# Graph attention kernel: earlier adjacency prefetch, copies of the projected rows on the scalar engine, folding spread over the first group, and the risk test of the fast layer-0 path

A Trainium2 kernel in raw Bass, reviewed for correctness before it was run.

## The reference

~~~python
import numpy as np
import jax
import jax.numpy as jnp
def _softmax(x, axis=-1):
    return jax.nn.softmax(x, axis=axis)
def _gelu(x):
    return jax.nn.gelu(x, approximate=True)
def _silu(x):
    return jax.nn.silu(x)
def _sigmoid(x):
    return jax.nn.sigmoid(x)
def _layernorm(x, axis=-1, eps=1e-05):
    m = jnp.mean(x, axis=axis, keepdims=True)
    v = jnp.var(x, axis=axis, keepdims=True)
    return (x - m) / jnp.sqrt(v + eps)
def _scatter_add(tgt, idx, src, axis=0):
    return tgt.at[idx].add(src)
def _segment_sum(src, seg, n):
    return jax.ops.segment_sum(src, seg, n)
kernel_name = 'mk_adj_preln_d2_adj_r2_26a72e'
def setup_inputs(seed: int=0):
    np.random.seed(seed)
    _w = jnp.asarray
    def _rec_inputs():
        import jax
        import jax.numpy as jnp
        _gk = jax.random.key(seed)
        x = -0.000929 + 1 * jax.random.normal(jax.random.fold_in(_gk, 1), (8192, 128), jnp.float32)
        _a = jax.random.bernoulli(jax.random.fold_in(_gk, 2), 0.00195312, (8192, 8192))
        _a = jnp.logical_or(_a, jnp.swapaxes(_a, -1, -2))
        _a = jnp.logical_or(_a, jnp.eye(8192, dtype=bool))
        adj = _a.astype(jnp.int32)
        return (x, adj)
    x, adj = _rec_inputs()
    def _L0_gnn_setup():
        import jax, jax.numpy as jnp
        import numpy as np
        N = 4096
        IN = 128
        OUT = 128
        THR = 0.0001
        ALPHA = 0.2
        NEG = -1000000000.0
        key = jax.random.key(seed)
        k1, k2, k3, k4 = jax.random.split(key, 4)
        inp = jax.random.normal(k1, (N, IN), jnp.float32)
        W = jax.random.normal(k2, (IN, OUT), jnp.float32) * (1.414 * np.sqrt(2.0 / (IN + OUT)))
        a = jax.random.normal(k3, (2 * OUT, 1), jnp.float32) * (1.414 * np.sqrt(2.0 / (2 * OUT + 1)))
        adj = jax.random.randint(k4, (N, N), 0, 2, jnp.int32)
        return {'input': inp, 'W': W, 'a': a, 'adj': adj, 'M': N}
    _L0_gnn_all = _L0_gnn_setup()
    _L0_gnn_in = {k: v for k, v in _L0_gnn_all.items() if k in ('W', 'a')}
    del _L0_gnn_all
    def _L1_gnn_setup():
        import jax, jax.numpy as jnp
        import numpy as np
        ALPHA = 0.2
        NEG_INF = -9000000000000000.0
        key = jax.random.key(seed)
        k1, k2, k3, k4 = jax.random.split(key, 4)
        N, F_IN, F_OUT = (4096, 128, 128)
        h = jax.random.normal(k1, (N, F_IN), dtype=jnp.float32)
        adj = jax.random.randint(k2, (N, N), 0, 2, dtype=jnp.int32)
        W = jax.random.normal(k3, (F_IN, F_OUT), dtype=jnp.float32) * (1.414 / np.sqrt(F_IN))
        a = jax.random.normal(k4, (2 * F_OUT, 1), dtype=jnp.float32) * (1.414 / np.sqrt(2 * F_OUT))
        return {'h': h, 'adj': adj, 'W': W, 'a': a}
    _L1_gnn_all = _L1_gnn_setup()
    _L1_gnn_in = {k: v for k, v in _L1_gnn_all.items() if k in ('W', 'a')}
    del _L1_gnn_all
    return {'x': x, 'adj': adj, 'L0_gnn_W': _L0_gnn_in['W'], 'L0_gnn_a': _L0_gnn_in['a'], 'L1_gnn_W': _L1_gnn_in['W'], 'L1_gnn_a': _L1_gnn_in['a']}
def reference(x, adj, L0_gnn_W, L0_gnn_a, L1_gnn_W, L1_gnn_a):
    import jax
    import jax.numpy as jnp
    def _L0_gnn_ref(input, W, a, adj, M):
        import jax, jax.numpy as jnp
        import numpy as np
        N = 4096
        IN = 128
        OUT = 128
        THR = 0.0001
        ALPHA = 0.2
        NEG = -1000000000.0
        h = input @ W
        a_src = a[:OUT, 0]
        a_dst = a[OUT:, 0]
        e = jax.nn.leaky_relu((h[:M] @ a_src)[:, None] + (h @ a_dst)[None, :], negative_slope=ALPHA)
        valid = (adj[:M] > 0) & (h.sum(axis=1) != 0)[None, :]
        att = jax.nn.softmax(jnp.where(valid, e, NEG), axis=1)
        att = jnp.where(valid, att, 0.0)
        L = valid.sum(axis=1).astype(h.dtype)
        top = att.max(axis=1)
        attention = jnp.where(att >= THR, att, 0.0) * L[:, None]
        attention = jnp.where((top > THR)[:, None], attention, 0.0)
        h_prime = attention @ h
        return jax.nn.elu(h[:M] + h_prime)
    def _L1_gnn_ref(h, adj, W, a):
        import jax, jax.numpy as jnp
        import numpy as np
        ALPHA = 0.2
        NEG_INF = -9000000000000000.0
        Wh = h @ W
        F_out = W.shape[1]
        e_src = Wh @ a[:F_out, 0]
        e_dst = Wh @ a[F_out:, 0]
        e = jax.nn.leaky_relu(e_src[:, None] + e_dst[None, :], negative_slope=ALPHA)
        attention = jax.nn.softmax(jnp.where(adj > 0, e, NEG_INF), axis=1)
        h_prime = attention @ Wh
        return h_prime
    h = jnp.maximum(_layernorm(x, axis=-1), 0.0)
    x = x + _L0_gnn_ref(h, L0_gnn_W, L0_gnn_a, adj, 8192)
    h = jnp.maximum(_layernorm(x, axis=-1), 0.0)
    x = x + _L1_gnn_ref(h, adj, L1_gnn_W, L1_gnn_a)
    return x
_drawn_inputs = setup_inputs
def setup_inputs(seed=0):
    import zlib
    import numpy as np
    out = dict(_drawn_inputs(seed))
    spreads = {}
    factors = {'L1_gnn_a': 8.0}
    for name, (base, spread) in spreads.items():
        noise = np.random.default_rng([zlib.crc32(name.encode()), seed]).standard_normal(out[name].shape)
        drawn = base * np.exp(spread * noise) if base else spread * noise
        out[name] = jnp.asarray(drawn.astype(out[name].dtype))
    for name, factor in factors.items():
        out[name] = (out[name] * factor).astype(out[name].dtype)
    return out
~~~

## The kernel before

This version passed the check below.

Parts that the change does not touch are left out, as marked.

~~~python
from contextlib import ExitStack
import concourse.bass as bass
from concourse import mybir
ALU = mybir.AluOpType
ACT = mybir.ActivationFunctionType
AX = mybir.AxisListType
F32 = mybir.dt.float32
BF16 = mybir.dt.bfloat16
U8 = mybir.dt.uint8
I32 = mybir.dt.int32
N = 8192
F = 128
P = 128
T = N // P
FZ = F + 1
ALPHA = 0.2
THR = 1e-4
EPS = 1e-5
CH = 2048
NC = N // CH
SLOTS = 2
ADJS = 3
ACCS = 3
UJ = 8
U = T // UJ
UC = U // NC
Q = 16
QT = T // Q
QN = QT * P
UN = 6
LEAD = 4
LOOPS = (T - LEAD) // UN
G0 = 4
GI = G0 * P
NG = T // G0
G1 = 8
CB = CH // P
PAIRS = T // 2
RING = 4
CP = PAIRS // NC
FOLDS = 4
FAST_SPREAD = 85.0
SHIFT = 30.0
MARGIN = 0.01
SMALL = 1e-30
NEVER = 1e30
def kernel_program(nc, x, adj, W0, a0, W1, a1, out):
    ctx = ExitStack()
    def sb(name, shape, dt=F32):
        return ctx.enter_context(nc.sbuf_tensor(name, shape, dt))
    def ps(name, cols):
        return ctx.enter_context(nc.psum_tensor(name, [P, cols], F32))
    sems = {}
    def sem(name):
        if name not in sems:
            sems[name] = ctx.enter_context(nc.semaphore(name))
        return sems[name]
    with ctx:
        arena = sb("arena", [P, 5 * N])
        def part(start, size):
            return arena[:, start:start + size]
        d_row = part(0, N)
        r_row = part(N, N)
        row2 = r_row
        weights = [part((2 + i) * N, N) for i in range(SLOTS)]
        adj_buf = [part(4 * N + i * CH, CH).bitcast(I32) for i in range(ADJS)]
        wT = [part(4 * N + ADJS * CH + i * UJ * P, UJ * P) for i in range(2)]
        h_all = sb("h_all", [P, T, FZ])
# ... lines 69 to 106 left out
            return psum[:, i * 512:(i + banks) * 512]
        turn = [bank(0, 2), bank(2, 2)]
        acc = [bank(4 + i) for i in range(ACCS)]
        spare = bank(7)
        x_mid = nc.dram_tensor("x_mid", [N, F], F32, kind="Internal").ap()
        h_mid = nc.dram_tensor("h_mid", [N, F], F32, kind="Internal").ap()
        r_mid = nc.dram_tensor("r_mid", [1, N], F32, kind="Internal").ap()
        d_mid = nc.dram_tensor("d_mid", [1, N], F32, kind="Internal").ap()
        edgesT = nc.dram_tensor("edgesT", [NG * NC, P, CB * GI], U8, kind="Internal").ap()
        def constants():
            made = sem("constants_made")
            with nc.Block() as block:
                @block.gpsimd
                def _(pool):
                    nc.gpsimd.memset(ident[:], 0.0).then_inc(made, 1)
                    pool.wait_ge(made, 1)
                    nc.gpsimd.affine_select(out=ident[:], in_=ident[:], compare_op=ALU.not_equal, fill=1.0,
                                            base=0, pattern=[[-1, P]], channel_multiplier=1).then_inc(made, 1)
                    pool.wait_ge(made, 2)
# ... lines 126 to 130 left out
        def prepare(layer, x_in, W_in, a_in):
# ... lines 132 to 134 left out
            at = 4 * N
            hnT = [part(at + i * QN, QN) for i in range(2)]
            at += 2 * QN
            st = part(at, 6 * T).rearrange("p (t k) -> p t k", k=6)
            at += 6 * T
            mean, var, std, rstd, tmp, d_valid, invalid = [part(at + i * T, T) for i in range(7)]
            at += 7 * T
            W_ext = part(at, F + 3)
            at += F + 4
            WT = part(at, P)
# ... lines 145 to 192 left out
            TQ = T // 4
            with nc.Block() as block:
                @block.sync
                def _(sp):
                    sp.dma_start(W_ext[:, 0:F], W_in).then_inc(w_loaded, 16)
                    sp.dma_start(a_three[:, 0:1], a_in[0:F, :]).then_inc(w_loaded, 16)
                    sp.dma_start(a_three[:, 1:2], a_in[F:2 * F, :]).then_inc(w_loaded, 16)
                    for i in range(4):
                        c = slice(i * TQ, (i + 1) * TQ)
                        sp.dma_start(x_all[:, c, :], x_view[:, c, :]).then_inc(x_loaded[i], 16)
                    if first:
                        for q in range(Q):
                            wait(sp, h_kept, 2 * Q, 2 * (q + 1))
                            sp.dma_start(h_view[:, q * QT:(q + 1) * QT, :], h_all[:, q * QT:(q + 1) * QT, 0:F])\
                                .then_inc(h_stored, 16)
                    wait(sp, rows_ready, 2, 1)
                    sp.dma_start(d_mid.rearrange("o (t p) -> (o t) p", p=P), d_rows[0:T, :]).then_inc(rows_stored, 16)
                    wait(sp, rows_ready, 2, 2)
                    sp.dma_start(r_mid.rearrange("o (t p) -> (o t) p", p=P), r_rows[0:T, :]).then_inc(rows_stored, 16)
                    wait(sp, rows_stored, 32, 32)
                    if first:
                        sp.wait_ge(h_stored, 16 * Q)
                @block.vector
                def _(dve):
                    links = [0]
                    def link(ins):
                        links[0] += 1
                        ins.then_inc(chain, 1)
                        dve.wait_ge(chain, links[0])
                    def variance(i):
                        wait(dve, x_loaded[i], 16, 16)
                        c = slice(i * TQ, (i + 1) * TQ)
                        for t in range(i * TQ, (i + 1) * TQ):
                            last = nc.vector.bn_stats(st[:, t, :], x_all[:, t, :])
# ... lines 227 to 236 left out
                    def inverse(i):
                        c = slice(i * TQ, (i + 1) * TQ)
                        wait(dve, std_ready, 4, i + 1)
                        link(nc.vector.reciprocal(rstd[:, c], std[:, c]))
                        link(nc.vector.tensor_tensor(tmp[:, c], rstd[:, c], rstd[:, c], ALU.mult))
                        link(nc.vector.tensor_tensor(tmp[:, c], tmp[:, c], var[:, c], ALU.mult))
                        link(nc.vector.tensor_scalar(tmp[:, c], tmp[:, c], -0.5, 1.5, ALU.mult, ALU.add))
                        link(nc.vector.tensor_tensor(rstd[:, c], rstd[:, c], tmp[:, c], ALU.mult))
                    def normalise(q):
                        for t in range(q * QT, (q + 1) * QT):
                            last = nc.vector.tensor_scalar(hn[:, t, :], x_all[:, t, :], mean[:, t:t + 1],
                                                           rstd[:, t:t + 1], ALU.subtract, ALU.mult)
                        last.then_inc(hn_ready, 1)
                    def keep(q):
                        tiles = slice(q * QT, (q + 1) * QT)
                        wait(dve, h_done, Q, q + 1)
                        nc.vector.tensor_copy(h_all[:, tiles, 0:F], h_ps[q % 2][:, :, 0:F]).then_inc(h_kept, 1)
                        nc.vector.tensor_copy(sd_col[:, tiles, :], h_ps[q % 2][:, :, F:F + 3]).then_inc(h_kept, 1)
                    wait(dve, W_turned, 1, 1)
                    nc.vector.tensor_copy(WT, ps_a[:, 0:P]).then_inc(WT_ready, 1)
                    wait(dve, Wa_done, 1, 1)
                    nc.vector.tensor_copy(W_ext[:, F:F + 3], ps_b[:, 0:3]).then_inc(W_ext_ready, 1)
                    variance(0)
                    for i in range(4):
                        if i < 3:
                            variance(i + 1)
                        inverse(i)
                        for q in range(i * Q // 4, (i + 1) * Q // 4):
                            normalise(q)
                            if q >= 2:
                                keep(q - 2)
                    keep(Q - 2)
                    keep(Q - 1)
                    wait(dve, h_kept, 2 * Q, 2 * Q)
                    d = sd_col[:, :, 1]
                    nc.vector.tensor_reduce(extremes[:, 0:1], d, AX.X, ALU.max)
                    if first:
                        nc.vector.tensor_scalar(invalid, sd_col[:, :, 2], 0.0, None, ALU.is_equal)
                    else:
                        nc.vector.tensor_scalar(invalid, d, 0.0, None, ALU.mult)
                    link(nc.vector.tensor_reduce(extremes[:, 1:2], d, AX.X, ALU.min))
                    nc.vector.tensor_scalar(extremes[:, 1:2], extremes[:, 1:2], -1.0, None, ALU.mult)
# ... lines 279 to 291 left out
                    nc.vector.tensor_scalar(exp_bias[:, 1:2], top[:], ALPHA - 1.0, None, ALU.mult)
                    nc.vector.tensor_scalar(lin[:], sd_col[:, :, 0], top[:, 0:1], 0.0, ALU.add, ALU.max)\
                        .then_inc(lin_ready, 1)
                    link(nc.vector.tensor_tensor(flag[:, 0:1], top[:], low[:], ALU.subtract))
                    link(nc.vector.tensor_scalar(flag[:, 2:3], flag[:, 0:1], FAST_SPREAD, None, ALU.is_gt))
                    link(nc.vector.tensor_tensor(flag[:, 2:3], flag[:, 2:3], flag[:, 1:2], ALU.max))
                    if first:
# ... lines 299 to 311 left out
                            .then_inc(mean_ready, 1)
                        dve.wait_ge(mean_done, 1)
                        nc.vector.tensor_copy(mean_row[:], hn_ps[0][:, 0:F])
                @block.scalar
                def _(act):
                    def deviation(i):
                        c = slice(i * TQ, (i + 1) * TQ)
                        wait(act, var_ready, 4, i + 1)
                        nc.scalar.activation(std[:, c], var[:, c], ACT.Sqrt).then_inc(std_ready, 1)
                    deviation(0)
                    for q in range(Q):
                        if q % (Q // 4) == 0 and q // (Q // 4) < 3:
                            deviation(q // (Q // 4) + 1)
                        wait(act, hn_turned, Q, q + 1)
                        if q >= 2:
                            wait(act, h_done, Q, q - 1)
                        nc.scalar.activation(hnT[q % 2], hn_ps[q % 2], ACT.Relu, accum_out=hn_sums[:, q:q + 1])\
                            .then_inc(hnT_ready, 1)
                    wait(act, lin_ready, 1, 1)
                    nc.scalar.activation(r_col[:], lin[:], ACT.Exp, scale=ALPHA - 1.0).then_inc(r_ready, 1)
                    nc.scalar.activation(D_col[:], sd_col[:, :, 1], ACT.Exp, scale=ALPHA, bias=exp_bias[:, 0:1])
                    nc.scalar.activation(rho_col[:], sd_col[:, :, 1], ACT.Exp, scale=1.0 - ALPHA, bias=exp_bias[:, 1:2])
                    nc.scalar.activation(low_exp[:, 0:1], low[:], ACT.Exp, scale=ALPHA, bias=exp_bias[:, 0:1])
                    nc.scalar.activation(low_exp[:, 1:2], low[:], ACT.Exp, scale=1.0 - ALPHA, bias=exp_bias[:, 1:2])
                @block.tensor
                def _(pe):
                    def turn_hn(q):
                        wait(pe, hn_ready, Q, q + 1)
                        if q >= 2:
                            wait(pe, hnT_ready, Q, q - 1)
                        for i in range(QT):
                            last = nc.tensor.transpose(hn_ps[q % 2][:, i * P:(i + 1) * P], hn[:, q * QT + i, :], ident[:])
                        last.then_inc(hn_turned, 1)
                    def products(q):
                        wait(pe, hnT_ready, Q, q + 1)
                        if q >= 2:
                            wait(pe, h_kept, 2 * Q, 2 * (q - 1))
                        for i in range(QT):
                            last = nc.tensor.matmul(h_ps[q % 2][:, i, :], hnT[q % 2][:, i * P:(i + 1) * P],
                                                    W_ext, start=True, stop=True)
                        last.then_inc(h_done, 1)
                    wait(pe, w_loaded, 48, 48)
                    nc.tensor.transpose(ps_a[:, 0:P], W_ext[:, 0:F], ident[:]).then_inc(W_turned, 1)
# ... lines 355 to 376 left out
        def general_path(layer, x_in, x_to):
# ... lines 378 to 381 left out
            LK = 2 * NC
# ... lines 383 to 404 left out
            SHIFT_LINKS = 4
            TILE_LINKS = SHIFT_LINKS + (3 if first else 1)
            FINISH_LINKS = 3
            RES = 32 if first else 16
# ... lines 409 to 427 left out
            def wait_adj(eng, it, st, i):
                no = st * LK + i
                eng.wait_ge(adj_loaded[no % ADJS], it * (UN * LK // ADJS * 16) + (no // ADJS + 1) * 16)
            def wait_slot(eng, it, st, c):
                wait(eng, turned, it, U, (st - SLOTS) * U + (c + 1) * UC if st >= SLOTS else 0)
# ... lines 433 to 436 left out
            def sync_rows(sp):
                def step(it, st):
                    for i in range(LK):
                        if runs(st, 0):
                            no = st * LK + i
                            wait(sp, adj_used, it, LK, no - ADJS + 1)
                            sp.dma_start(adj_buf[no % ADJS], adj_view[it * UN + st, :, i % NC, :])\
                                .then_inc(adj_loaded[no % ADJS], 16)
                        if i == 2 and runs(st, 3):
                            b = (st - 3) % ACCS
# ... lines 447 to 455 left out
                if first:
                    sp.dma_start(h_all[:, :, 0:F], h_mid.rearrange("(t p) f -> p t f", p=P)).then_inc(h_restored, 16)
                steps(sp, step)
                for b in range(ACCS):
                    sp.wait_ge(stored[b], 16 * len(range(b, T, ACCS)))
            def scalar_rows(act):
                def move_unit(it, st, u):
                    if runs(st, 1):
                        wait(act, turned, it, U, (st - 1) * U + u + 1)
                        wait(act, summed, it, U, (st - 1) * U + u - 1)
                        nc.scalar.activation(wT[u % 2], turn[u % 2], ACT.Identity)\
                            .then_inc(by_act, 1)
                def step(it, st):
                    for c in range(NC):
                        for u in range(c * UC, (c + 1) * UC):
                            move_unit(it, st, u)
                        if first and c == 1 and runs(st, 2):
                            wait(act, acc_read, it, 1, st - 1)
                            wait(act, rest_link, it, 2, (st - 3) * 2 + 1)
                            nc.scalar.activation(y_exp[:], y[:], ACT.Relu, scale=-1.0).then_inc(y_neg_ready, 1)
                            wait(act, y_neg_ready, it, 1, st - 1)
                            nc.scalar.activation(y_exp[:], y_exp[:], ACT.Exp, scale=-1.0).then_inc(y_exp_ready, 1)
                    if runs(st, 0):
                        wait(act, m_ready, it, 1, st + 1)
                        for c in range(NC):
                            w = weights[st % SLOTS][:, chunk(c)]
                            wait(act, lrelu_done, it, NC, st * NC + c + 1)
                            nc.scalar.activation(w, w, ACT.Exp, bias=neg_m[:, st % SLOTS:st % SLOTS + 1])\
                                .then_inc(e_ready, 1)
# ... lines 485 to 518 left out
            def vector_rows(dve):
# ... lines 520 to 526 left out
                def probe(it, st, c):
# ... lines 528 to 530 left out
                    nc.vector.scalar_tensor_tensor(w, adj_buf[(st * LK + c) % ADJS], 0.0, row2[:, chunk(c)],
                                                   ALU.is_gt, ALU.mult).then_inc(adj_used, 1)
                    wait(dve, adj_used, it, LK, st * LK + c + 1)
                    nc.vector.tensor_reduce(v_part[:, c:c + 1], w, AX.X, ALU.max).then_inc(probe_link, 1)
# ... lines 535 to 612 left out
                def step(it, st):
# ... lines 614 to 616 left out
                    if makes:
# ... lines 618 to 625 left out
                        if first:
                            for c in range(NC):
                                threshold(it, st, c)
                    if first and finishes:
                        finish_elu(it, st)
                dve.wait_ge(d_loaded, 16)
# ... lines 632 to 638 left out
        def groups_of(eng, groups, group):
# ... lines 640 to 644 left out
            group(0, groups - 2)
            group(0, groups - 1)
        def acc_tile(group, tiles, k):
            first_bank = (4 if tiles == G0 else 0) + group % 2 * (tiles // 2)
            b = bank(first_bank + k // 2)
            return b[:, k % 2 * 256:k % 2 * 256 + FZ]
        def load_r(sp, r_loaded):
            sp.dma_start(r_row[:, 0:G1 * P], r_mid[:, 0:G1 * P].partition_broadcast(P)).then_inc(r_loaded[0], 16)
            sp.dma_start(r_row[:, G1 * P:N], r_mid[:, G1 * P:N].partition_broadcast(P)).then_inc(r_loaded[1], 16)
        def fold(h_folded):
            D = D_col[:].rearrange("p (t o) -> p t o", o=1)
            nc.vector.tensor_copy(h_all[:, :, F:FZ], D)
            for i in range(FOLDS):
                c = slice(i * T // FOLDS, (i + 1) * T // FOLDS)
                nc.vector.tensor_tensor(h_all[:, c, 0:F], h_all[:, c, 0:F], D[:, c].to_broadcast([P, T // FOLDS, F]),
                                        ALU.mult).then_inc(h_folded, 1)
        def fast_path_0(x_in, x_to):
            n = "f0_"
            h_folded = sem(n + "h_folded")
            r_loaded = [sem(n + f"r_loaded{i}") for i in range(2)]
            adj_loaded = [sem(n + f"adj_loaded{i}") for i in range(G0)]
            masked = sem(n + "masked")
            counted = sem(n + "counted")
            turned = sem(n + "turned")
            formed = sem(n + "formed")
            copied = sem(n + "copied")
            summed = sem(n + "summed")
            edges_stored = [sem(n + f"edges_stored{i}") for i in range(2)]
            counts_read = sem(n + "counts_read")
            acc_read = sem(n + "acc_read")
            y_neg_ready = sem(n + "y_neg_ready")
            y_exp_ready = sem(n + "y_exp_ready")
            res_loaded = sem(n + "res_loaded")
            out_ready = sem(n + "out_ready")
            stored = sem(n + "stored")
            chain = sem(n + "finish_chain")
            LINKS = 7
            assert G0 * CH <= N
            adj_in = [part(i * CH, CH).bitcast(I32) for i in range(G0)]
            at = 2 * N
            edges = [part(at + i * GI * CB // 2, GI * CB // 2).bitcast(BF16).rearrange("p (t c) -> p t c", t=G0)
                     for i in range(2)]
            at += GI * CB
            wTs = [part(at + i * 2 * GI, 2 * GI) for i in range(RING)]
            at += RING * 2 * GI
            edge_out = [part(at + i * CB * GI // 4, CB * GI // 4).bitcast(U8) for i in range(2)]
            at += CB * GI // 2
            copies = part(at, CH // 2).bitcast(BF16)
            at += CH // 2
            cnt = [part(at + i * G0 * NC, G0 * NC).rearrange("p (t c) -> p t c", c=NC) for i in range(2)]
            at += 2 * G0 * NC
            ne, zs, fl = [part(at + i * G0, G0) for i in range(3)]
            at += 3 * G0
            xr, hr, yy, ye, xo = [part(at + i * GI, GI) for i in range(5)]
            at += 5 * GI
            assert at <= 5 * N
            edge_ps = [bank(i).bitcast(BF16) for i in range(RING)]
            x_view = x_in.rearrange("(g t p) f -> g p t f", p=P, t=G0)
            h_view = h_mid.rearrange("(g t p) f -> g p t f", p=P, t=G0)
            out_view = x_to.rearrange("(g t p) f -> g p t f", p=P, t=G0)
            adj_view = adj.rearrange("(t p) (c n) -> t p c n", p=P, n=CH)
            def sync_rows(sp):
                def group(it, g):
                    for c in range(NC):
                        for k in range(G0):
                            u = g * NC + c
                            wait_in(sp, masked, it, NC * G0, (u - 1) * G0 + k + 1)
                            sp.dma_start(adj_in[k], adj_view[it * (2 * G0) + (g * G0 + k), :, c, :])\
                                .then_inc(adj_loaded[k], 16)
                        if g * NC + c >= 2:
                            store_edges(it, g, c - 2)
                        if c == 2:
                            if g >= 1:
                                wait_in(sp, out_ready, it, 1, g)
                                sp.dma_start(out_view[it * 2 + (g - 1)], xo.rearrange("p (t f) -> p t f", t=G0))\
                                    .then_inc(stored, 16)
                            sp.dma_start(xr.rearrange("p (t f) -> p t f", t=G0), x_view[it * 2 + g])\
                                .then_inc(res_loaded, 16)
                            sp.dma_start(hr.rearrange("p (t f) -> p t f", t=G0), h_view[it * 2 + g])\
                                .then_inc(res_loaded, 16)
                def store_edges(it, g, c):
                    if c < 0:
                        g, c = g - 1, c + NC
                    wait_in(sp, copied, it, PAIRS, g * PAIRS + (c + 1) * CP)
                    sp.dma_start(edgesT[it * (2 * NC) + (g * NC + c)], edge_out[c % 2]).then_inc(edges_stored[c % 2], 16)
                load_r(sp, r_loaded)
# ... lines 731 to 736 left out
                for i in range(2):
                    sp.wait_ge(edges_stored[i], 16 * NG * NC // 2)
            def scalar_rows(act):
                def count(it, g, c, k):
                    if c >= NC:
# ... lines 742 to 744 left out
                    u = g * NC + c
                    wait_in(act, masked, it, NC * G0, u * G0 + k + 1)
                    wait_in(act, counted, it, NC * G0, u * G0 + k)
                    if c == 0 and k == 0:
                        wait_in(act, counts_read, it, 1, g - 1)
                    nc.scalar.activation(copies, edges[c % 2][:, k, :], ACT.Identity,
                                         accum_out=cnt[g % 2][:, k, c:c + 1]).then_inc(counted, 1)
                def group(it, g):
                    for p in range(PAIRS):
                        c, q = p // CP, p % CP
                        m = g * PAIRS + p
                        wait_in(act, formed, it, 2 * PAIRS, 2 * (m + 1))
                        if q == 0 and g * NC + c >= 2:
                            act.wait_ge(edges_stored[c % 2], it * (NC * 16) + (g * NC + c) // 2 * 16)
                        nc.scalar.activation(edge_out[c % 2][:, q * 2 * GI:(q + 1) * 2 * GI], edge_ps[m % RING],
                                             ACT.Identity).then_inc(copied, 1)
                        if q < G0:
                            count(it, g, c + 1, q)
                        if p == 9 and g >= 1:
                            elu(it, g - 1)
                def elu(it, g):
                    wait_in(act, acc_read, it, 1, g + 1)
                    nc.scalar.activation(ye, yy, ACT.Relu, scale=-1.0).then_inc(y_neg_ready, 1)
                    wait_in(act, y_neg_ready, it, 1, g + 1)
                    nc.scalar.activation(ye, ye, ACT.Exp, scale=-1.0).then_inc(y_exp_ready, 1)
                for k in range(G0):
# ... lines 771 to 773 left out
            def tensor_rows(pe):
                def turn_pair(it, g, p):
# ... lines 776 to 781 left out
                    if q == 0:
                        wait_in(pe, masked, it, NC * G0, (g * NC + c + 1) * G0)
                    wait_in(pe, copied, it, PAIRS, m - RING + 1)
                    for b in range(2):
                        for k in range(G0):
# ... lines 787 to 790 left out
                def sum_pair(it, g, p):
# ... lines 792 to 794 left out
                    for b in range(2):
                        j = 2 * p + b
                        if g == 0 and j % (T // FOLDS) == 0:
                            pe.wait_ge(h_folded, j // (T // FOLDS) + 1)
                        wait_in(pe, formed, it, 2 * PAIRS, m * 2 + b + 1)
                        for k in range(G0):
                            last = nc.tensor.matmul(acc_tile(g, G0, k), wTs[m % RING][:, b * GI + k * P:b * GI + (k + 1) * P],
                                                    h_all[:, j, :], start=(j == 0 and k % 2 == 0), stop=(j == T - 1),
                                                    skip_group_check=True)
                    last.then_inc(summed, 1)
                def group(it, g):
                    for p in range(PAIRS):
                        turn_pair(it, g, p + 2)
                        sum_pair(it, g, p)
                turn_pair(0, 0, 0)
                turn_pair(0, 0, 1)
                groups_of(pe, NG, group)
            def vector_rows(dve):
                def mark(it, g, c, k):
                    if c >= NC:
                        g, c = g + 1, c - NC
                    if g >= NG:
                        return
                    u = g * NC + c
                    dve.wait_ge(adj_loaded[k], it * (2 * NC * 16) + (u + 1) * 16)
                    wait_in(dve, turned, it, PAIRS, (u - 1) * CP)
                    wait_in(dve, counted, it, NC * G0, (u - 2) * G0 + k + 1)
                    nc.vector.tensor_scalar(edges[c % 2][:, k, :], adj_in[k], 0.0, None, ALU.is_gt).then_inc(masked, 1)
                def form(it, g, p):
                    m = g * PAIRS + p
                    wait_in(dve, turned, it, PAIRS, m + 1)
                    wait_in(dve, summed, it, PAIRS, m - RING + 1)
                    for b in range(2):
                        nc.vector.scalar_tensor_tensor(wTs[m % RING][:, b * GI:(b + 1) * GI],
# ... lines 829 to 835 left out
                def finish(it, g):
                    four = bass.ds(it * (2 * G0) + g * G0, G0)
                    wait_in(dve, summed, it, PAIRS, (g + 1) * PAIRS)
                    wait_in(dve, counted, it, NC * G0, (g + 1) * NC * G0)
                    nc.vector.tensor_reduce(ne, cnt[g % 2], AX.X, ALU.add).then_inc(counts_read, 1)
                    for k in range(G0):
                        last = nc.vector.tensor_copy(zs[:, k:k + 1], acc_tile(g, G0, k)[:, F:FZ])
                    link(last, it, g, 1)
                    link(nc.vector.tensor_scalar(fl, r_col[:, four], low_exp[:, 1:2], low_exp[:, 0:1],
                                                 ALU.max, ALU.mult), it, g, 2)
                    nc.vector.scalar_tensor_tensor(at_risk[:, four], zs, THR * 1000.0, fl, ALU.mult, ALU.is_gt)
                    link(nc.vector.tensor_scalar(zs, zs, SMALL, None, ALU.max), it, g, 3)
                    link(nc.vector.reciprocal(zs, zs), it, g, 4)
                    wait_in(dve, counts_read, it, 1, g + 1)
                    link(nc.vector.tensor_tensor(zs, zs, ne, ALU.mult), it, g, 5)
                    dve.wait_ge(res_loaded, it * 64 + (g + 1) * 32)
                    for k in range(G0):
                        cols = slice(k * F, (k + 1) * F)
                        last = nc.vector.scalar_tensor_tensor(yy[:, cols], acc_tile(g, G0, k)[:, 0:F], zs[:, k:k + 1],
                                                              hr[:, cols], ALU.mult, ALU.add)
                    last.then_inc(acc_read, 1)
# ... lines 857 to 860 left out
                    if g >= 1:
                        dve.wait_ge(stored, it * 32 + g * 16)
                    nc.vector.tensor_tensor(xo, ye, xr, ALU.add).then_inc(out_ready, 1)
                def group(it, g):
                    if g == 1:
                        dve.wait_ge(r_loaded[1], 16)
                    for p in range(PAIRS):
                        c, q = p // CP, p % CP
                        form(it, g, p)
                        if q < G0:
                            mark(it, g, c + 1, q)
                        if p == 5 and g >= 1:
                            finish(it, g - 1)
                        if p == 11 and g >= 1:
                            finish_elu(it, g - 1)
                for k in range(G0):
                    mark(0, 0, 0, k)
                fold(h_folded)
                dve.wait_ge(r_loaded[0], 16)
                groups_of(dve, NG, group)
                finish(0, NG - 1)
                finish_elu(0, NG - 1)
                dve.wait_ge(out_ready, NG)
                nc.vector.tensor_reduce(flag[:, 0:1], at_risk[:], AX.X, ALU.max)
            return sync_rows, scalar_rows, tensor_rows, vector_rows
        def weigh_risk():
            ready, counted = sem("risk_counted"), sem("risk_flagged")
            with nc.Block() as block:
# ... lines 889 to 892 left out
                def _(dve):
                    dve.wait_ge(ready, 1)
                    nc.vector.tensor_scalar(flag[:, 1:2], spare[:, 0:1], 0.0, None, ALU.is_gt).then_inc(counted, 1)
                    dve.wait_ge(counted, 1)
                    nc.vector.tensor_tensor(path_f[:, 0:1], edges_kept[:], flag[:, 1:2], ALU.max).then_inc(counted, 1)
                    dve.wait_ge(counted, 2)
                    nc.vector.tensor_copy(path[:, 0:1], path_f[:, 0:1])
        def fast_path_1(x_in, x_to):
# ... lines 901 to 913 left out
            LINKS = 5
# ... lines 915 to 927 left out
            def sync_rows(sp):
# ... lines 929 to 946 left out
                sp.wait_ge(stored, 16 * NG1)
            def scalar_rows(act):
                pass
            def tensor_rows(pe):
                def group(it, g):
                    for j in range(T):
# ... lines 953 to 955 left out
                        if g == 0 and j % (T // FOLDS) == 0:
                            pe.wait_ge(h_folded, j // (T // FOLDS) + 1)
                        wait_in(pe, formed, it, T, m + 1)
                        for k in range(G1):
# ... lines 960 to 964 left out
            def vector_rows(dve):
# ... lines 966 to 980 left out
                def finish(it, g):
# ... lines 982 to 984 left out
                    link(last, it, g, 1)
                    link(nc.vector.tensor_scalar(em, zs, 0.0, None, ALU.is_le), it, g, 2)
                    link(nc.vector.tensor_scalar(zs, zs, SMALL, None, ALU.max), it, g, 3)
                    link(nc.vector.reciprocal(zs, zs), it, g, 4)
                    dve.wait_ge(res_loaded, it * 32 + (g + 1) * 16)
                    for k in range(G1):
                        cols = slice(k * F, (k + 1) * F)
                        last = nc.vector.scalar_tensor_tensor(xr[:, cols], mean_row[:], em[:, k:k + 1], xr[:, cols],
                                                              ALU.mult, ALU.add)
# ... lines 994 to 996 left out
                    for k in range(G1):
                        cols = slice(k * F, (k + 1) * F)
                        last = nc.vector.scalar_tensor_tensor(xo[:, cols], acc_tile(g, G1, k)[:, 0:F], zs[:, k:k + 1],
                                                              xr[:, cols], ALU.mult, ALU.add)
                    last.then_inc(acc_read, 1)
                    wait_in(dve, acc_read, it, 1, g + 1)
                    nc.vector.tensor_copy(em[:, 0:1], zs[:, 0:1]).then_inc(out_ready, 1)
                def group(it, g):
                    if g == 1:
                        dve.wait_ge(r_loaded[1], 16)
                    for j in range(T):
                        form(it, g, j)
                        if j == 3 and g >= 1:
                            finish(it, g - 1)
                fold(h_folded)
                dve.wait_ge(r_loaded[0], 16)
                groups_of(dve, NG1, group)
                finish(0, NG1 - 1)
            return sync_rows, scalar_rows, tensor_rows, vector_rows
        def run_paths(layer, fast, general):
            def unless_flagged(eng, which):
                flagged = eng.value_load(path[0:1, layer:layer + 1], min_val=0, max_val=1)
                with eng.If(flagged < 1):
                    fast[which](eng)
# ... lines 1021 to 1024 left out
            for choose in (unless_flagged, if_flagged):
                if choose is if_flagged and layer == 0:
                    weigh_risk()
                with nc.Block() as block:
# ... lines 1029 to 1031 left out
                    @block.scalar
                    def _(act):
                        choose(act, 1)
                    @block.tensor
                    def _(pe):
# ... lines 1037 to 1045 left out
_INS = ['x', 'adj', 'L0_gnn_W', 'L0_gnn_a', 'L1_gnn_W', 'L1_gnn_a']
_OUTS = [((8192, 128), 'float32')]
def kernel(**inputs):
# ... lines 1049 to 1054 left out
    for name in _INS:
        a = _np.ascontiguousarray(inputs[name])
        arrays[f"in_{name}_dram"] = a
        args.append(nc.dram_tensor(f"in_{name}_dram", a.shape, _mybir.dt.from_np(a.dtype), kind="ExternalInput").ap())
    for i, (shape, dtype) in enumerate(_OUTS):
        dt = _mybir.dt.from_np(_np.dtype(dtype))
        args.append(nc.dram_tensor(f"out_{i}_dram", shape, dt, kind="ExternalOutput").ap())
# ... lines 1062 to 1066 left out
~~~

## The change

The change shortens the start of both layers. The first four adjacency chunks are loaded during `prepare`, so the layer-0 fast path finds them in SBUF. The PSUM copies of `h` and of the score columns move from the vector engine to the scalar engine, and scaling `h_all` by `D` is cut into eight pieces interleaved with the first group's work. The risk factor becomes `THR * 1.001`, so the risk test calls for the general path only where an attention weight could really fall below the threshold.

~~~diff
--- before.py
+++ after.py
@@ -37,9 +37,9 @@
 CB = CH // P
 PAIRS = T // 2
 RING = 4
 CP = PAIRS // NC
-FOLDS = 4
+FOLDS = 8
 FAST_SPREAD = 85.0
 SHIFT = 30.0
 MARGIN = 0.01
 SMALL = 1e-30
@@ -112,8 +112,12 @@
         h_mid = nc.dram_tensor("h_mid", [N, F], F32, kind="Internal").ap()
         r_mid = nc.dram_tensor("r_mid", [1, N], F32, kind="Internal").ap()
         d_mid = nc.dram_tensor("d_mid", [1, N], F32, kind="Internal").ap()
         edgesT = nc.dram_tensor("edgesT", [NG * NC, P, CB * GI], U8, kind="Internal").ap()
+        assert G0 * CH <= N
+        adj_in = [part(i * CH, CH).bitcast(I32) for i in range(G0)]
+        adj_in_loaded = [sem(f"adj_in_loaded{i}") for i in range(G0)]
+        adj_view = adj.rearrange("(t p) (c n) -> t p c n", p=P, n=CH)
         def constants():
             made = sem("constants_made")
             with nc.Block() as block:
                 @block.gpsimd
@@ -200,8 +204,10 @@
                     for i in range(4):
                         c = slice(i * TQ, (i + 1) * TQ)
                         sp.dma_start(x_all[:, c, :], x_view[:, c, :]).then_inc(x_loaded[i], 16)
                     if first:
+                        for k in range(G0):
+                            sp.dma_start(adj_in[k], adj_view[k, :, 0, :]).then_inc(adj_in_loaded[k], 16)
                         for q in range(Q):
                             wait(sp, h_kept, 2 * Q, 2 * (q + 1))
                             sp.dma_start(h_view[:, q * QT:(q + 1) * QT, :], h_all[:, q * QT:(q + 1) * QT, 0:F])\
                                 .then_inc(h_stored, 16)
@@ -211,8 +217,10 @@
                     sp.dma_start(r_mid.rearrange("o (t p) -> (o t) p", p=P), r_rows[0:T, :]).then_inc(rows_stored, 16)
                     wait(sp, rows_stored, 32, 32)
                     if first:
                         sp.wait_ge(h_stored, 16 * Q)
+                        for k in range(G0):
+                            sp.wait_ge(adj_in_loaded[k], 16)
                 @block.vector
                 def _(dve):
                     links = [0]
                     def link(ins):
@@ -246,13 +254,8 @@
                         for t in range(q * QT, (q + 1) * QT):
                             last = nc.vector.tensor_scalar(hn[:, t, :], x_all[:, t, :], mean[:, t:t + 1],
                                                            rstd[:, t:t + 1], ALU.subtract, ALU.mult)
                         last.then_inc(hn_ready, 1)
-                    def keep(q):
-                        tiles = slice(q * QT, (q + 1) * QT)
-                        wait(dve, h_done, Q, q + 1)
-                        nc.vector.tensor_copy(h_all[:, tiles, 0:F], h_ps[q % 2][:, :, 0:F]).then_inc(h_kept, 1)
-                        nc.vector.tensor_copy(sd_col[:, tiles, :], h_ps[q % 2][:, :, F:F + 3]).then_inc(h_kept, 1)
                     wait(dve, W_turned, 1, 1)
                     nc.vector.tensor_copy(WT, ps_a[:, 0:P]).then_inc(WT_ready, 1)
                     wait(dve, Wa_done, 1, 1)
                     nc.vector.tensor_copy(W_ext[:, F:F + 3], ps_b[:, 0:3]).then_inc(W_ext_ready, 1)
@@ -262,12 +265,8 @@
                             variance(i + 1)
                         inverse(i)
                         for q in range(i * Q // 4, (i + 1) * Q // 4):
                             normalise(q)
-                            if q >= 2:
-                                keep(q - 2)
-                    keep(Q - 2)
-                    keep(Q - 1)
                     wait(dve, h_kept, 2 * Q, 2 * Q)
                     d = sd_col[:, :, 1]
                     nc.vector.tensor_reduce(extremes[:, 0:1], d, AX.X, ALU.max)
                     if first:
@@ -317,17 +316,25 @@
                     def deviation(i):
                         c = slice(i * TQ, (i + 1) * TQ)
                         wait(act, var_ready, 4, i + 1)
                         nc.scalar.activation(std[:, c], var[:, c], ACT.Sqrt).then_inc(std_ready, 1)
+                    def keep(q):
+                        tiles = slice(q * QT, (q + 1) * QT)
+                        wait(act, h_done, Q, q + 1)
+                        nc.scalar.activation(h_all[:, tiles, 0:F], h_ps[q % 2][:, :, 0:F], ACT.Identity)\
+                            .then_inc(h_kept, 1)
+                        nc.scalar.activation(sd_col[:, tiles, :], h_ps[q % 2][:, :, F:F + 3], ACT.Identity)\
+                            .then_inc(h_kept, 1)
                     deviation(0)
                     for q in range(Q):
                         if q % (Q // 4) == 0 and q // (Q // 4) < 3:
                             deviation(q // (Q // 4) + 1)
                         wait(act, hn_turned, Q, q + 1)
-                        if q >= 2:
-                            wait(act, h_done, Q, q - 1)
                         nc.scalar.activation(hnT[q % 2], hn_ps[q % 2], ACT.Relu, accum_out=hn_sums[:, q:q + 1])\
                             .then_inc(hnT_ready, 1)
+                        if q >= 1:
+                            keep(q - 1)
+                    keep(Q - 1)
                     wait(act, lin_ready, 1, 1)
                     nc.scalar.activation(r_col[:], lin[:], ACT.Exp, scale=ALPHA - 1.0).then_inc(r_ready, 1)
                     nc.scalar.activation(D_col[:], sd_col[:, :, 1], ACT.Exp, scale=ALPHA, bias=exp_bias[:, 0:1])
                     nc.scalar.activation(rho_col[:], sd_col[:, :, 1], ACT.Exp, scale=1.0 - ALPHA, bias=exp_bias[:, 1:2])
@@ -650,20 +657,19 @@
             return b[:, k % 2 * 256:k % 2 * 256 + FZ]
         def load_r(sp, r_loaded):
             sp.dma_start(r_row[:, 0:G1 * P], r_mid[:, 0:G1 * P].partition_broadcast(P)).then_inc(r_loaded[0], 16)
             sp.dma_start(r_row[:, G1 * P:N], r_mid[:, G1 * P:N].partition_broadcast(P)).then_inc(r_loaded[1], 16)
-        def fold(h_folded):
+        def fold(h_folded, i):
             D = D_col[:].rearrange("p (t o) -> p t o", o=1)
-            nc.vector.tensor_copy(h_all[:, :, F:FZ], D)
-            for i in range(FOLDS):
-                c = slice(i * T // FOLDS, (i + 1) * T // FOLDS)
-                nc.vector.tensor_tensor(h_all[:, c, 0:F], h_all[:, c, 0:F], D[:, c].to_broadcast([P, T // FOLDS, F]),
-                                        ALU.mult).then_inc(h_folded, 1)
+            if i == 0:
+                nc.vector.tensor_copy(h_all[:, :, F:FZ], D)
+            c = slice(i * T // FOLDS, (i + 1) * T // FOLDS)
+            nc.vector.tensor_tensor(h_all[:, c, 0:F], h_all[:, c, 0:F], D[:, c].to_broadcast([P, T // FOLDS, F]),
+                                    ALU.mult).then_inc(h_folded, 1)
         def fast_path_0(x_in, x_to):
             n = "f0_"
             h_folded = sem(n + "h_folded")
             r_loaded = [sem(n + f"r_loaded{i}") for i in range(2)]
-            adj_loaded = [sem(n + f"adj_loaded{i}") for i in range(G0)]
             masked = sem(n + "masked")
             counted = sem(n + "counted")
             turned = sem(n + "turned")
             formed = sem(n + "formed")
@@ -678,10 +684,8 @@
             out_ready = sem(n + "out_ready")
             stored = sem(n + "stored")
             chain = sem(n + "finish_chain")
             LINKS = 7
-            assert G0 * CH <= N
-            adj_in = [part(i * CH, CH).bitcast(I32) for i in range(G0)]
             at = 2 * N
             edges = [part(at + i * GI * CB // 2, GI * CB // 2).bitcast(BF16).rearrange("p (t c) -> p t c", t=G0)
                      for i in range(2)]
             at += GI * CB
@@ -701,17 +705,18 @@
             edge_ps = [bank(i).bitcast(BF16) for i in range(RING)]
             x_view = x_in.rearrange("(g t p) f -> g p t f", p=P, t=G0)
             h_view = h_mid.rearrange("(g t p) f -> g p t f", p=P, t=G0)
             out_view = x_to.rearrange("(g t p) f -> g p t f", p=P, t=G0)
-            adj_view = adj.rearrange("(t p) (c n) -> t p c n", p=P, n=CH)
             def sync_rows(sp):
                 def group(it, g):
                     for c in range(NC):
                         for k in range(G0):
+                            if g == 0 and c == 0:
+                                continue
                             u = g * NC + c
                             wait_in(sp, masked, it, NC * G0, (u - 1) * G0 + k + 1)
                             sp.dma_start(adj_in[k], adj_view[it * (2 * G0) + (g * G0 + k), :, c, :])\
-                                .then_inc(adj_loaded[k], 16)
+                                .then_inc(adj_in_loaded[k], 16)
                         if g * NC + c >= 2:
                             store_edges(it, g, c - 2)
                         if c == 2:
                             if g >= 1:
@@ -815,9 +820,9 @@
                         g, c = g + 1, c - NC
                     if g >= NG:
                         return
                     u = g * NC + c
-                    dve.wait_ge(adj_loaded[k], it * (2 * NC * 16) + (u + 1) * 16)
+                    dve.wait_ge(adj_in_loaded[k], it * (2 * NC * 16) + (u + 1) * 16)
                     wait_in(dve, turned, it, PAIRS, (u - 1) * CP)
                     wait_in(dve, counted, it, NC * G0, (u - 2) * G0 + k + 1)
                     nc.vector.tensor_scalar(edges[c % 2][:, k, :], adj_in[k], 0.0, None, ALU.is_gt).then_inc(masked, 1)
                 def form(it, g, p):
@@ -842,9 +847,9 @@
                         last = nc.vector.tensor_copy(zs[:, k:k + 1], acc_tile(g, G0, k)[:, F:FZ])
                     link(last, it, g, 1)
                     link(nc.vector.tensor_scalar(fl, r_col[:, four], low_exp[:, 1:2], low_exp[:, 0:1],
                                                  ALU.max, ALU.mult), it, g, 2)
-                    nc.vector.scalar_tensor_tensor(at_risk[:, four], zs, THR * 1000.0, fl, ALU.mult, ALU.is_gt)
+                    nc.vector.scalar_tensor_tensor(at_risk[:, four], zs, THR * 1.001, fl, ALU.mult, ALU.is_gt)
                     link(nc.vector.tensor_scalar(zs, zs, SMALL, None, ALU.max), it, g, 3)
                     link(nc.vector.reciprocal(zs, zs), it, g, 4)
                     wait_in(dve, counts_read, it, 1, g + 1)
                     link(nc.vector.tensor_tensor(zs, zs, ne, ALU.mult), it, g, 5)
@@ -866,17 +871,19 @@
                         dve.wait_ge(r_loaded[1], 16)
                     for p in range(PAIRS):
                         c, q = p // CP, p % CP
                         form(it, g, p)
+                        if g == 0 and p % (PAIRS // FOLDS) == 0 and p < PAIRS - PAIRS // FOLDS:
+                            fold(h_folded, p // (PAIRS // FOLDS) + 1)
                         if q < G0:
                             mark(it, g, c + 1, q)
                         if p == 5 and g >= 1:
                             finish(it, g - 1)
                         if p == 11 and g >= 1:
                             finish_elu(it, g - 1)
+                fold(h_folded, 0)
                 for k in range(G0):
                     mark(0, 0, 0, k)
-                fold(h_folded)
                 dve.wait_ge(r_loaded[0], 16)
                 groups_of(dve, NG, group)
                 finish(0, NG - 1)
                 finish_elu(0, NG - 1)
@@ -1005,11 +1012,13 @@
                     if g == 1:
                         dve.wait_ge(r_loaded[1], 16)
                     for j in range(T):
                         form(it, g, j)
+                        if g == 0 and j % (T // FOLDS) == 0 and j < T - T // FOLDS:
+                            fold(h_folded, j // (T // FOLDS) + 1)
                         if j == 3 and g >= 1:
                             finish(it, g - 1)
-                fold(h_folded)
+                fold(h_folded, 0)
                 dve.wait_ge(r_loaded[0], 16)
                 groups_of(dve, NG1, group)
                 finish(0, NG1 - 1)
             return sync_rows, scalar_rows, tensor_rows, vector_rows
~~~

## The check

The check is the build for the chip, then a run in the instruction-level simulator with its race detector on. The run must end, and the outputs must be finite and agree with the reference within bounds. The ways it can end:

A. it passes
B. a data race: two accesses to the same memory (SBUF, PSUM or DRAM) that nothing orders, a PSUM bank conflict among them
C. a semaphore race: a wait that different increments can meet, or an increment or clear that is not ordered with a wait and can change what the wait sees
D. deadlock or hang: instructions wait on each other for ever, whether the build finds the cycle, the simulator stops, or the run times out
E. NaN or inf turns up in an output or on the way
F. wrong values: finite, but they differ from the reference by more than the check allows
G. a read of memory that was never written or still holds another tile's data, or an access out of bounds
H. the build refuses the kernel: no space, an operand or instruction that the hardware rules do not allow, or a check of the builder such as low-precision accumulation
I. the chip stops the program with an error

## The review, before the run

**`keep` on ScalarE.**
- PE reuse of `h_ps[q % 2]` still waits for `h_kept` at `2 * (q - 1)`, which is both copies of `keep(q - 2)`.
- The removed wait protected `hnT[q % 2]` from `products(q - 2)`. Trip q-1 now ends with `keep(q - 2)`, whose `wait(act, h_done, Q, q + 1)` demands q-1, the same count as before, ahead of the Relu of trip q.
- `h_kept` still gets 32 increments per layer from one engine. SP waits for `2 * (q + 1)` and VectorE for `2 * Q` before reading `sd_col`.
- ScalarE later reads `sd_col`, which it wrote itself. That read follows `lin_ready`, which VectorE raises after its `h_kept` wait.
- Deadlock: `inverse(3)` needs `deviation(3)`, issued at q = 8. That needs `keep(6)`, hence `products(6)` and turns up to about 8. `normalise(8)` precedes `inverse(3)` in VectorE order, so there is no cycle.
- PSUM: one ScalarE instruction over two banks is already used on `turn[u % 2]`. Identity in fp32 preserves the values, so the zero test on column 2 is unaffected.

**Adjacency prefetch.**
- Each `adj_in_loaded[k]` gets 16 in `prepare`, and the fast path skips only `g == 0 and c == 0`. Chunk u therefore still brings the count to `(u + 1) * 16`, which is what `mark` waits for.
- The chunk for u = 1 waits for `masked` at k+1, after the first chunk has been read.
- `groups_of` ends with groups 14 and 15 at `it = 0`. The `g >= 1` tests on finishing imply that g = 0 is traced only once, outside the runtime loop.
- SP waits for all four loads before `prepare` ends, so the general path can reuse the region as `d_row`.
- Region: four chunks of 2048 fill exactly `part(0, N)`. The definitions of `x_all` and `hn` are among the omitted lines. Each needs N columns, and the small buffers begin at `at = 4 * N`. That fits the two lying at 2N to 4N, as `weights` does, with 0 to 2N free. If either lay at 0, this DMA would race with it. This is the place that deserves the least trust.

**Folding.**
- With `FOLDS = 8` each piece covers 8 tiles. In layer 0, fold 0 precedes the loop and folds 1 to 7 follow `form` at p = 0, 4, ..., 24, giving eight increments.
- PE waits at j = 0, 8, ..., 56 for 1 to 8. Fold k comes after `form(4k - 4)`, which needs `summed` at 4k-7, that is `sum_pair(4k - 8)`. That pair needs only k-1 increments, so the ring of four cannot lock.
- Layer 1 folds at j = 0, 8, ..., 48. Piece k is issued about one fold ahead of its first use, so the same argument holds.
- The copy into column F covers all tiles and is in fold 0, ahead of its increment. Later folds write tiles that PE has not been released to read.
- `h_mid` is stored before the end of `prepare`, so folding in place spoils neither the residual nor a later restore.

**Risk factor.**
- With 1000, `zs * 0.1` exceeds the smallest weight at a typical degree near 33, so the general path almost surely overwrote the layer-0 fast result. The fast result now may stand, and its arithmetic matters.
- A weight is `max(r_i, rho_j) * D_j`, with `D = exp(ALPHA * (d - top) + SHIFT)`, `rho = exp((1 - ALPHA) * (d - top))` and `r = exp((ALPHA - 1) * max(s + top, 0))`. This is the leaky exponential up to a row factor.
- `fl` is the same expression at `low`, so it bounds the smallest weight from below. If `1.001 * THR * Z <= fl`, no weight is cut, and 0.1 % is ample for fp32 rounding.
- Scaling by `ne / zs` and adding `hr` matches `L` and the residual. Rows at risk still send the layer to the general path.

**Build and memory.** Four semaphores replace four, and no SBUF is added. `adj_view` and `adj_in` are defined before `prepare`. Shapes and the int32 dtype match on both sides of the new DMA.

Chances: A 0.82, B 0.07, C 0.01, D 0.02, E 0.01, F 0.04, G 0.01, H 0.02, I 0.00.

Forecast: A

## The result

The version passed the check.

## Which parts matter

Each of these was run through the same check:

- the change without its part at lines 215 to 269 (from `@block.vector`) of the kernel before: failed with a data race ("PsumBankConflict: PSUM bank conflict (core 0): Activation READ(psum) and the earlier DVE READ(psum) both use PSUM bank 2, partitions 0-31, and nothing orders them: the earlier instruction is DVE instruction #69 and engine Activation is only synchronized with DVE instructions through #63. Two engines may not access one 2048-byte PSUM bank within the same 32-partition quadrant at the same time, reads included and whether or not their bytes overlap (here partitions 0-127 on DVE and 0-127 on Activation): the bank is one single-ported RAM per partition and th")

## Why

The version passed, so no counted order below broke for the inputs used. One run with a part left out bears directly on one place; the rest rests on the code and on the pass.

**Copies moved to ScalarE.** The change deletes `keep` from VectorE and adds it to ScalarE. The run without the VectorE part left both engines copying. It failed with a PSUM bank conflict between "Activation READ(psum) and the earlier DVE READ(psum)". `h_done` releases both engines and neither waits for the other. That is a conflict although both sides only read. The two `keep` copies of `h_ps` fit the message, but it names a bank, not a tensor.

**The removed wait on `h_done`.** `wait(act, h_done, Q, q - 1)` kept the Relu of trip q from overwriting `hnT[q % 2]` while `products(q - 2)` read it. Now trip q-1 ends with `keep(q - 2)`, whose wait is for `(q - 2) + 1 = q - 1`, the same count. With `keep` one trip later, ScalarE's own `h_done` waits would reach `products(q - 3)` only before that Relu; the buffer would then be open unless the order of `turn_hn` and `products` on PE, in lines left out, covers it (not run). PE still waits for both `h_kept` increments of `keep(q - 2)` before `products(q)` rewrites the bank.

**Adjacency prefetch.** `prepare` gives each `adj_in_loaded[k]` its first 16. The fast path skips exactly that load with `if g == 0 and c == 0: continue`. So `mark` still meets `(u + 1) * 16` at every chunk. Without the skip, the reload of chunk 0 would wait for a `masked` count of zero or less, so for nothing, and `mark` would already be satisfied by the 16 from `prepare`. Nothing would then order the DMA's write of `adj_in[k]` with VectorE's read of it (not run). SP also waits for all four loads before `prepare` ends, so the general path can reuse the bytes.

**Folding in pieces.** Piece k scales tiles 8k to 8k+7, and PE waits at j = 8k for k+1 increments. Layer 0 issues piece k after `form(4k - 4)`, for k = 1 to 7. That form waits for `sum_pair(4k - 8)`, which needs k-1 increments, and k have been issued by then. The turn it needs, `turn_pair(4k - 4)`, follows `sum_pair(4k - 7)` in PE order, which also needs k-1.

A later placement can lock. Suppose piece k came after `form(4k + 4)`. On VectorE that form precedes the fold and waits for `sum_pair(4k)`. On PE, `sum_pair(4k)` precedes its `summed` increment and waits for the fold. Neither could move (not run).

Column F of `h_all` is filled for all tiles in piece 0, ahead of the first increment.

**Risk factor.** `fl` is the row's weight formula taken at the lowest d, so it is a lower bound on every weight in the row. With `THR * 1.001`, a row is flagged unless that bound is at least 1.001 times the threshold share of `zs`. An unflagged row therefore has no weight to cut, apart from rounding. With the factor 1000, any row with more than ten edges was flagged, since `zs` is at least the edge count times `fl`.

**Not settled.** No run shows whether the layer-0 fast result stood or the general path replaced it. If any row was still flagged, the general path wrote the answer and the fast arithmetic was not tested by the output. The prefetch, the folding and the risk factor were not run apart. The pass covers this input set only.

## On a chip

The Trainium skill's page "ScalarE: Activation LUTs" gives Identity a table budget of 1 ULP, a stop criterion of the table generator and not a measured error, so that figure alone does not show the copies of `h` and of the score columns to be bit-equal to VectorE's. The zero test on column 2 reads one of these copies; the page has an input of ±0 go to a constant of the function, not through the polynomial. It also holds that a chip raises an error when two engines use one PSUM bank and quadrant at once, by "PSUM — Partial Sum Buffer", which is the fault of the run without the VectorE part. No chip run is shown.

## The review in hindsight

The forecast was right. The deciding steps were counts: `keep(q - 2)` "demands q-1, the same count as before", the chunk count `(u + 1) * 16` with the first load skipped, and "the ring of four cannot lock". Each follows from printed lines, the chunk count with the added inference that g = 0 is traced once (the loop in `groups_of` is left out), and agrees with the pass.

The review had one real gap. Its PSUM steps covered one ScalarE instruction over two banks and the PE reuse of `h_ps`, but not ScalarE's new reads against the PSUM reads left on VectorE, such as the copies of `ps_a` and `ps_b` and the later `mean_row` copy. The run with VectorE's `keep` left in shows that read against read on one bank is enough to fail. The pass closes this, not the review.

Its place of least trust, the region under the prefetch, was a fair choice, and the pass closed that too. The remark that the fast result "now may stand" was rightly hedged, since no run shows which path wrote the answer.

## What to carry to other kernels

When a copy out of PSUM moves from one engine to another, check that every access to that bank left on the old engine is ordered with the new engine's: two unordered reads from different engines in one bank and quadrant are already a conflict. When a wait is deleted, find what now covers the same access ahead of the same write, such as another wait that reaches the same count. When a first load moves to an earlier phase, check that the old load is skipped and that the semaphore keeps the counts its waits expect.
